# A change to a kernel

A Trainium2 kernel in Tile. Each change is traced through the code before it is run; then its result is given, and at the end why.

## The inputs

The reference program's inputs, by name, type and shape:

~~~text
L0_attn_inputs: float32 [8, 1024, 128]
L0_attn_ln_gamma: float32 [128]
L0_attn_ln_beta: float32 [128]
L0_attn_Wq: float32 [16, 16]
L0_attn_bq: float32 [16]
L0_attn_Wk: float32 [16, 16]
L0_attn_bk: float32 [16]
L0_attn_Wv: float32 [16, 16]
L0_attn_bv: float32 [16]
L0_attn_Wp: float32 [16, 16]
L0_attn_u_bias: float32 [8, 16]
L0_attn_v_bias: float32 [8, 16]
L0_attn_Wo: float32 [128, 128]
L0_attn_bo: float32 [128]
L0_ffn_Wr1: float32 [128, 64]
L0_ffn_br1: float32 [64]
L0_ffn_ln_scale: float32 [64]
L0_ffn_ln_bias: float32 [64]
L0_ffn_Wr2: float32 [64, 8]
L0_ffn_br2: float32 [8]
L0_ffn_W1: float32 [8, 128, 1024]
L0_ffn_b1: float32 [8, 1024]
L0_ffn_W2: float32 [8, 512, 128]
L0_ffn_b2: float32 [8, 128]
~~~

## The kernel

This version passes the check below. Parts that the changes do not touch are left out, as marked.

~~~python
import math
from contextlib import ExitStack
import numpy as np
import concourse.bass as bass
import concourse.bass_types as bass_types
import concourse.tile as tile
from concourse import mybir
from concourse.masks import make_identity
from concourse._compat import with_exitstack
F32 = mybir.dt.float32
BF16 = mybir.dt.bfloat16
I32 = mybir.dt.int32
AF = mybir.ActivationFunctionType
ALU = mybir.AluOpType
AX = mybir.AxisListType
PSUM = bass.MemoryType.PSUM
P = 128
NB, S, D = 8, 1024, 128
H, DH = 8, 16
HG = 4
NG = H // HG
NT = S // P
NTT = NB * NT
QB = 512
NQ = S // QB
TQ = QB // P
NE, FF = 8, 512
NFC = FF // P
DR = 64
BT = 256
HB = BT // P
WBUFS, XBUFS = 4, 7
NPAIR = 2 * NB * S
NBLK = NPAIR // BT + NE - 1
NB_A = NB - 2
# ... lines 36 to 38 left out
REG = NB * S + BT
KB = NB * S // BT
XW = D + 2
WW = 2 * FF + NFC * D + 2 * NFC + 1
SCALE = 1.0 / math.sqrt(D)
BIG = -1.0e30
PBUFS = 3
NRT = 2 * NT
ROUTES = {1: 0, 3: NRT, 5: 2 * NRT, 7: 3 * NRT}
C_PPAD, C_RPAD = 0, 256
C_BM, C_ONE, C_BLK = 768, 776, 777
C_END = 905
def _constants():
# ... lines 52 to 88 left out
    rev = np.tile(NE - np.arange(NE), (P, 1))
# ... lines 90 to 111 left out
def kernel_body(ctx: ExitStack, tc: tile.TileContext, a: dict, out: bass.AP):
# ... lines 113 to 115 left out
    keep = ctx.enter_context(tc.tile_pool(name="keep", bufs=1))
    dram = ctx.enter_context(tc.tile_pool(name="dram", bufs=1, space=bass.MemoryType.DRAM))
    xs = dram.tile([NE * REG + BT, XW], F32, name="xs")
    ys = dram.tile([NPAIR + NB2 * BT, D], F32, name="ys")
    xall = keep.tile([P, NTT, D], F32, name="xall")
    nc.sync.dma_start(xall[:, 0:NT, :], x_v[:, 0:NT, :])
    ident = keep.tile([P, P], F32, name="ident")
    make_identity(nc, ident)
    ones = keep.tile([P, P], F32, name="ones")
    nc.gpsimd.memset(ones, 1.0)
    wr1_sb = keep.tile([P, DR], F32, name="wr1_sb")
    wr2_sb = keep.tile([DR, NE], F32, name="wr2_sb")
    wr2h = keep.tile([DR, NE], F32, name="wr2h")
    lns = keep.tile([DR, 2], F32, name="lns")
    lt = keep.tile([P, P], F32, name="lt")
    rev = keep.tile([P, NE], F32, name="rev")
    rows_bc = keep.tile([P, DR + NE + D], F32, name="rows_bc")
    mv1 = keep.tile([P, NTT, 2], F32, name="mv1")
    mv2 = keep.tile([P, NTT, 2], F32, name="mv2")
    r1 = keep.tile([P, NTT], F32, name="r1")
    offs = keep.tile([P, NE], F32, name="offs")
    dsts = keep.tile([P, NTT, 2], I32, name="dsts")
    zero = keep.tile([P, HB * XW], F32, name="zero")
    onesb = keep.tile([P, P], BF16, name="onesb")
    nc.vector.memset(onesb, 1.0)
    ltb = keep.tile([P, P], BF16, name="ltb")
    wo_p = keep.tile([P, D], F32, name="wo_p")
    rxs = [keep.tile([P, QB], F32, name=f"rx{g}") for g in range(NG)]
    brow = keep.tile([P, 2, NBLK], I32, name="brow")
    yoff = keep.tile([P, NB2, HB], I32, name="yoff")
    base = keep.tile([P, 2, NE], F32, name="base")
    rem_a = keep.tile([P, NE], F32, name="rem_a")
    rk = ctx.enter_context(tc.tile_pool(name="rk", bufs=1))
    rk3 = ctx.enter_context(tc.tile_pool(name="rk3", bufs=3))
    inv = dram.tile([2, P, TQ * HG], F32, name="inv")
    rk2 = ctx.enter_context(tc.tile_pool(name="rk2", bufs=2))
    ps_ms = ctx.enter_context(tc.tile_pool(name="ps_ms", bufs=1, space=PSUM))
    def bank(name):
        return ps_ms.tile([P, QB], F32, name=name, tag="ms")
    outbox, sent, fetched, tails = [], [], [], []
    def apart(these, earlier):
        for i in these:
            for j in earlier:
                tc.declare_no_dep(i, j, reason="other rows")
    def late_scatter(scatter, k, n):
        ins = scatter(k, n).ins
        apart([ins], fetched + tails)
        sent.append(ins)
    def rsqrt(pool, r, var, eps, use=""):
        n = var.shape[1]
        v = pool.tile([P, NRT], F32, name="rs_v", tag=f"rs_v{use}")[:, 0:n]
        s = pool.tile([P, NRT], F32, name="rs_s", tag=f"rs_s{use}")[:, 0:n]
        nc.vector.tensor_scalar(v, var, float(eps), None, ALU.add)
        nc.vector.tensor_scalar(s.bitcast(I32), v.bitcast(I32), 1, None, ALU.logical_shift_right)
        yield -1
        nc.vector.tensor_scalar(r.bitcast(I32), s.bitcast(I32), -1.0, 1597463007.0, ALU.mult, ALU.add)
        yield -1
        for _ in range(3):
            nc.vector.tensor_tensor(s, r, r, ALU.mult)
            nc.vector.scalar_tensor_tensor(s, s, -0.5, v, ALU.mult, ALU.mult)
            yield -1
            nc.vector.scalar_tensor_tensor(r, s, 1.5, r, ALU.add, ALU.mult)
            yield -1
    def moments(pool, mv, src, n):
        st = pool.tile([P, 6], F32, name=f"st_{n}", tag="bnst")
        nc.vector.bn_stats(st, src)
        nc.vector.bn_aggr(mv[:, n, :], st)
    def col(mv, k):
        return mv[:, :, k:k + 1].rearrange("p n o -> p (n o)")
    xs_v = bass_types.dram_disjoint_views(xs, 2 * NTT)
# ... lines 186 to 188 left out
    with ExitStack() as at:
        apk = at.enter_context(tc.tile_pool(name="apk", bufs=2))
        acst = at.enter_context(tc.tile_pool(name="acst", bufs=1))
        sct = [at.enter_context(tc.tile_pool(name=f"ps_s{k}", bufs=1, space=PSUM)) for k in range(6)]
        ps_av = at.enter_context(tc.tile_pool(name="ps_av", bufs=1, space=PSUM))
        gb = acst.tile([P, 2], F32, name="gb")
        blk = acst.tile([P, P], F32, name="blk")
        nc.scalar.dma_start(blk, a["cst"][:, C_BLK:C_BLK + P])
        kus = [acst.tile([P, S], F32, name=f"ku{g}") for g in range(NG)]
        kls = [acst.tile([P, S + 1], F32, name=f"kl{g}") for g in range(NG)]
        for t in kls:
            nc.vector.memset(t[:, S:S + 1], 0.0)
        identb = acst.tile([P, P], BF16, name="identb")
        make_identity(nc, identb)
        mu = acst.tile([P, P + 1], BF16, name="mu")
# ... lines 204 to 206 left out
        wide = acst.tile([P, (2 * TQ - 1) * P], F32, name="wide")
# ... lines 208 to 212 left out
        blkb = acst.tile([P, P], BF16, name="blkb")
# ... lines 214 to 216 left out
        spl = [acst.tile([P, TQ, P], BF16, name=f"spl{k}") for k in range(2)]
        for t in spl:
            nc.vector.memset(t, 0.0)
        wv_p = acst.tile([P, HG, NG, DH], F32, name="wv_p")
        bv = acst.tile([P, 1], F32, name="bv")
        halfs = acst.tile([P, NG], F32, name="halfs")
        vas = [acst.tile([P, NT, HG, 3, DH], F32, name=f"va{k}") for k in range(2)]
# ... lines 224 to 227 left out
        wc = [acst.tile([P, 2, P], F32, name=f"wc{g}") for g in range(NG)]
        bias = [acst.tile([P, 2], F32, name=f"bias{g}") for g in range(NG)]
        with tc.tile_pool(name="setup", bufs=1) as sp:
            cst = sp.tile([P, C_BLK], F32, name="cst")
            nc.scalar.dma_start(cst, a["cst"][:, 0:C_BLK])
            small = sp.tile([DH, 4, DH], F32, name="small")
            for i, n in enumerate(("Wq", "Wk", "Wv", "Wp")):
                nc.scalar.dma_start(small[:, i, :], a[n])
            sb = sp.tile([DH, 3], F32, name="sb")
            for i, n in enumerate(("bq", "bk", "bv")):
                nc.scalar.dma_start(sb[:, i:i + 1], a[n].rearrange("(p o) -> p o", o=1))
            rep = sp.tile([DH, P], F32, name="rep")
            nc.scalar.dma_start(rep, a["rep"])
            uv = sp.tile([P, 2], F32, name="uv")
# ... lines 242 to 245 left out
            row = sp.tile([1, DR + NE + D], F32, name="row")
# ... lines 247 to 271 left out
            rp = sp.tile([P, 67], F32, name="rp")
# ... lines 273 to 279 left out
            def blocks(dst, i, h0, n):
                nc.vector.tensor_tensor(
                    dst,
                    rp[:, DH * i:DH * i + DH].unsqueeze(1).to_broadcast([P, n, DH]),
                    cst[:, C_BM + h0:C_BM + h0 + n].unsqueeze(2).to_broadcast([P, n, DH]),
                    ALU.mult,
                )
            wq_p = [sp.tile([P, HG, 32], F32, name=f"wq_p{g}") for g in range(NG)]
            wk_p = [sp.tile([P, HG, 32], F32, name=f"wk_p{g}") for g in range(NG)]
# ... lines 289 to 293 left out
            wq_b = sp.tile([P, H, DH], F32, name="wq_b")
            blocks(wq_b, 0, 0, H)
            wp_b = sp.tile([P, H, DH], F32, name="wp_b")
# ... lines 297 to 299 left out
            wqT = sp.tile([P, P], F32, name="wqT")
            nc.vector.tensor_copy(wqT, pt[:, 0:P])
            bcol = sp.tile([P, 2], F32, name="bcol")
            nc.vector.tensor_tensor(bcol, uv, rp[:, 64:65].to_broadcast([P, 2]), ALU.add)
            for g in range(NG):
# ... lines 305 to 308 left out
                gm = sp.tile([P, 2, P], F32, name=f"gm{g}")
# ... lines 310 to 320 left out
        ap1 = at.enter_context(tc.tile_pool(name="ap1", bufs=1))
        ap2 = at.enter_context(tc.tile_pool(name="ap2", bufs=2))
        app = at.enter_context(tc.tile_pool(name="app", bufs=PBUFS))
        blocks_ = [(b, g, qc) for b in range(NB) for g in range(NG) for qc in range(NQ)]
        units = [_units(qc) for qc in range(NQ)]
        NU = len(units[0])
        a_units = [("own", TQ - 1)] + [("oth", t) for t in range(TQ)] + [("dia", 0)] + [("own", t) for t in range(TQ - 1)]
        def flat(t):
            return t.rearrange("p j c -> p (j c)")
        def prepare(b):
            sl = slice(b * NT, (b + 1) * NT)
            for n in range(b * NT, (b + 1) * NT):
                moments(rk, mv1, xall[:, n, :], n)
                if n % 2:
                    yield
            var, var2 = col(mv1, 1)[:, sl], rk.tile([P, NT], F32, name=f"var2{b}", tag="var2")
            rb = rk.tile([P, NT], F32, name=f"rb{b}", tag="rb")
            yield from rsqrt(rk, r1[:, sl], var, 1e-5, "p")
            nc.vector.tensor_tensor(var2, r1[:, sl], r1[:, sl], ALU.mult)
            nc.vector.tensor_tensor(var2, var2, var, ALU.mult)
            yield
            yield from rsqrt(rk, rb, var2, 1e-5, "p")
            nc.vector.tensor_tensor(r1[:, sl], r1[:, sl], rb, ALU.mult)
            xn = ap1.tile([P, NT, D], F32, name=f"xn{b}", tag="xn")
            nc.gpsimd.tensor_tensor(xn, xall[:, sl, :], col(mv1, 0)[:, sl].unsqueeze(2).to_broadcast([P, NT, D]), ALU.subtract)
            nc.gpsimd.tensor_tensor(xn, xn, r1[:, sl].unsqueeze(2).to_broadcast([P, NT, D]), ALU.mult)
            yield
            nc.gpsimd.tensor_tensor(xall[:, sl, :], xall[:, sl, :], rows_bc[:, DR + NE:].unsqueeze(1).to_broadcast([P, NT, D]), ALU.add)
            xts[b] = xt = ap1.tile([P, S], F32, name=f"xT{b}", tag="xT")
# ... lines 350 to 356 left out
        def spare(name):
            return ap2.tile([P, 2, TQ, P], F32, name=name, tag="up")[:, 0].rearrange("p t c -> p (t c)")
        def keys(b, g, s):
            u, xt, kl, ku, bs = f"{b}_{g}", xts[b], kls[g], kus[g], bias[g]
            tbs = []
            for hf in range(NQ):
                tb = apk.tile([P, 2, QB], F32, name=f"tb{u}_{hf}", tag="tb")
                nc.sync.dma_start(tb, a["tab"][g][:, :, hf * QB:hf * QB + QB])
                tbs.append(tb)
            yield 8
            z = apk.tile([P, S + 1], F32, name=f"z{u}", tag="z")
            zu = apk.tile([P, S], F32, name=f"zu{u}", tag="zu")
            kt = ap1.tile([P, S], F32, name=f"kt{u}", tag="kt")
            s.update(zs=(z, zu), ks=(kl, ku))
            nc.vector.memset(z[:, S:S + 1], 0.0)
            yield
            for hf in range(NQ):
                c, tb = slice(hf * QB, hf * QB + QB), tbs[hf]
                for k, t in enumerate((z, kt)):
                    yield 0
                    pq = bank(f"pq{u}_{hf}_{k}")
                    nc.tensor.matmul(pq, lhsT=wc[g][:, k, :], rhs=xt[:, c], start=True, stop=True)
                    nc.vector.scalar_tensor_tensor(t[:, c], pq, bs[:, k:k + 1], tb[:, k, :], ALU.add, ALU.mult)
                    yield
                zs = spare(f"zs{u}_{hf}")
                nc.gpsimd.tensor_scalar(zs, kt[:, c], halfs[:, 1:2], None, ALU.mult)
                nc.gpsimd.tensor_tensor(z[:, c], z[:, c], zs, ALU.add)
            for j in range(HG):
                r, e = 32 * j, 32 * j + DH
                nc.sync.dma_start(kl[r:e, 0:S], kt[r:e, :])
                nc.sync.dma_start(ku[r:e, :], kt[r:e, :])
                nc.sync.dma_start(zu[r:e, :], z[r:e, 0:S])
                nc.sync.dma_start(zu[e:r + 32, :], z[e:r + 32, 1:S + 1])
            yield
        def values(b):
            xt, va = xts[b], vas[b % 2]
            vt = ap2.tile([P, S + 1], F32, name=f"vt{b}", tag="vt")
            for g in range(NG):
                state[b, g].update(vt=vt, va=va[:, :, :, g:g + 2, :])
            nc.vector.memset(vt[:, S:S + 1], 0.0)
            for hf in range(NQ):
                c = slice(hf * QB, hf * QB + QB)
                yield 0
                pv = bank(f"pv{b}_{hf}")
                nc.tensor.matmul(pv, lhsT=wv_p.rearrange("p j g d -> p (j g d)"), rhs=xt[:, c], start=True, stop=True)
                nc.scalar.activation(vt[:, c], pv, AF.Identity, bias=bv)
                yield
            for hf in range(NQ):
                yield 0
                pt = bank(f"vt{b}_{hf}")
                for n in range(TQ):
                    k = hf * QB + n * P
                    nc.tensor.transpose(pt[:, n * P:(n + 1) * P], vt[:, k:k + P], ident)
                to = va[:, hf * TQ:(hf + 1) * TQ].rearrange("p n j o d -> p (n j) o d")
                pt_ = pt.rearrange("p (m g d) -> p m g d", g=NG, d=DH)
                for g in range(NG):
                    nc.scalar.copy(to[:, :, 2 * g, :], pt_[:, :, g, :])
                yield
        def band(n):
            b, g, qc = blocks_[n]
            s, q0 = state[b, g], qc * QB
            pd = ap1.tile([P, QB], F32, name=f"pd{n}", tag="pd")
# ... lines 419 to 425 left out
            bs = ap3.tile([P, QB], F32, name=f"bs{n}", tag="bs")
# ... lines 427 to 435 left out
        def scores(k):
            return sct[k].tile([P, QB], F32, name=f"sc{k}", tag=f"sc{k}")
        def pieces_a(n, k):
            qc = blocks_[n][2]
            q0, o0 = qc * QB, (1 - qc) * QB
            kind, t = a_units[k]
            if kind == "dia":
                return [(1, q0 + t * P, q0 + t * P, P, t * P) for t in range(TQ)]
            if kind == "oth":
                return [(1 - qc, q0 + t * P, o0, QB, 0)]
            w = (t + 1) * P
            return [(0, q0 + t * P, q0, w, 0)] + ([(1, q0 + t * P, q0 + w, QB - w, w)] if t < TQ - 1 else [])
        def pieces_b(n, k):
            qc = blocks_[n][2]
            return [(up, kt * P, qc * QB + c0, c1 - c0, c0) for up, kt, c0, c1 in units[qc][k][0]]
# ... lines 451 to 466 left out
        def open_a(n, k):
            kind, t = a_units[k]
            return (kind, blocks_[n][2], t) == ("oth", 0, TQ - 1)
        def greatest(n, k, js, ps):
# ... lines 471 to 475 left out
            for j, p in zip(js, ps):
                if kind == "oth":
                    nc.vector.tensor_reduce(oth[:, t, j:j + 1], p, AX.X, ALU.max)
                else:
                    m0 = (TQ - 1 - t) * P
                    jk = ap1.tile([P, QB], F32, name=f"jk{n}_{k}_{j}", tag="jk")
                    nc.vector.tensor_tensor_reduce(jk, p, wide[:, m0:m0 + QB], 1.0, 3.0 * BIG,
                                                   ALU.add, ALU.max, own[:, t, j:j + 1])
        def copy_up(n, js, i, p, up):
            nc.scalar.copy(up[:, i].rearrange("p t c -> p (t c)"), p)
        def diagonal(n, js, up):
            nc.gpsimd.affine_select(out=up, in_=up, compare_op=ALU.is_ge, fill=BIG, base=-2,
                                    pattern=[[0, len(js)], [0, TQ], [1, P]], channel_multiplier=-1)
            yield
            nc.vector.tensor_reduce(mx[n][:, 3].rearrange("p t j -> p j t")[:, js[0]:js[0] + len(js), :], up, AX.X, ALU.max)
            yield
        def lower(n, j, p, first):
            r = slice(32 * j, 32 * j + 32)
            nc.tensor.matmul(p, lhsT=onesb[r, :], rhs=mts[n][r, :], start=first, stop=not first)
        def power(n, k, js, ps, between):
            if (n, k) not in pxs:
                pxs[n, k] = app.tile([P, HG, QB], F32, name=f"px{n}_{k}", tag="px")
            for j, p in zip(js, ps):
                nc.scalar.activation(pxs[n, k][:, j, :], p, AF.Exp)
                if between:
                    between.pop(0)()
        def cut(n, k):
            px = pxs[n, k]
            for up, c, lo, hi in units[blocks_[n][2]][k][1]:
                w = px[:, :, lo:hi]
                if up == 2:
                    nc.gpsimd.memset(px[0:1, :, lo:hi], 0.0)
                elif up:
                    nc.gpsimd.affine_select(out=w, in_=w, compare_op=ALU.is_ge, fill=0.0, base=c - P - 2 - lo,
                                            pattern=[[0, HG], [-1, hi - lo]], channel_multiplier=1)
                else:
                    nc.gpsimd.affine_select(out=w, in_=w, compare_op=ALU.is_ge, fill=0.0, base=0,
                                            pattern=[[0, HG], [1, hi - lo]], channel_multiplier=-1)
        def shifts(n):
            sp_ = spl[n % 2].rearrange("p t (j x) -> p t j x", x=32)
            most = ap2.tile([P, TQ, HG], F32, name=f"most{n}", tag="most")
# ... lines 517 to 525 left out
            pt = ps_ms.tile([P, QB], BF16, name=f"mt{n}", tag="ms")
            for t in range(TQ):
                nc.tensor.transpose(pt[:, t * P:(t + 1) * P], spl[n % 2][:, t, :], identb)
            mts[n] = ap3.tile([P, QB], BF16, name=f"mT{n}", tag="mT")
            nc.scalar.copy(mts[n], pt)
            yield
        def weigh(n, k, split):
            b, g, qc = blocks_[n]
            va, px = state[b, g]["va"], pxs.pop((n, k))
            if k == 0:
                avs[n] = ps_av.tile([P, QB], F32, name=f"av{n}", tag="av")
# ... lines 537 to 545 left out
        def beside(n):
# ... lines 547 to 551 left out
            eb = ap1.tile([P, QB], F32, name=f"eb{n}", tag="eb")
# ... lines 553 to 559 left out
        def close(n):
            b, g, qc = blocks_[n]
            cx = rk3.tile([P, QB], F32, name=f"cx{n}", tag="cx")
            nc.vector.tensor_tensor(cx, avs.pop(n), ebs.pop(n), ALU.add)
            sm = rk2.tile([P, TQ * HG], F32, name=f"sm{n}", tag="sm")
# ... lines 565 to 568 left out
            rd = rk2.tile([P, TQ * HG], F32, name=f"rd{n}", tag="rd")
# ... lines 570 to 598 left out
        def small(name, shape, u, dt=F32):
            return rk.tile([P] + shape, dt, name=f"{name}{u}", tag=name)
        def route(t0, late):
            u, sl, nt = f"{t0}", slice(t0, t0 + NRT), NRT
            quads = [range(k, k + TQ) for k in range(0, nt, TQ)]
            n_q = len(quads)
            w = [P, TQ, D]
            wh = [P, TQ, DR]
            rw = small("rw", [nt, XW], u)
            r2 = small("r2", [nt], u)
            yield from rsqrt(rk, r2, col(mv2, 1)[:, sl], 1e-5)
            def rows(q):
                qs = slice(t0 + q[0], t0 + q[-1] + 1)
                xn = rw[:, q[0]:q[-1] + 1, 0:D]
                nc.gpsimd.tensor_tensor(xn, xall[:, qs, :], col(mv2, 0)[:, qs].unsqueeze(2).to_broadcast(w), ALU.subtract)
                nc.gpsimd.tensor_tensor(xn, xn, r2[:, q[0]:q[-1] + 1].unsqueeze(2).to_broadcast(w), ALU.mult)
            hs = small("hs", [nt, DR], u)
            mvh = small("mvh", [nt, 2], u)
            xlTs, hTs, ths = {}, {}, {}
            def turned(q):
                pt = bank(f"yt{u}_{q[0]}")
                for i, n in enumerate(q):
                    nc.tensor.transpose(pt[:, i * P:(i + 1) * P], rw[:, n, 0:D], ident)
                xlTs[q] = rk2.tile([P, QB], F32, name=f"xlT{u}_{q[0]}", tag="xlT")
                nc.scalar.copy(xlTs[q], pt)
            def narrowed(q):
                ph = bank(f"ph{u}_{q[0]}")[:, 0:TQ * DR].rearrange("p (n k) -> p n k", k=DR)
                xlT = xlTs.pop(q)
                for i in range(TQ):
                    nc.tensor.matmul(ph[:, i, :], lhsT=xlT[:, i * P:(i + 1) * P], rhs=wr1_sb, start=True, stop=True)
                nc.vector.tensor_tensor(hs[:, q[0]:q[-1] + 1, :], ph, rows_bc[:, 0:DR].unsqueeze(1).to_broadcast(wh), ALU.add)
            rows(quads[0])
            yield
            rows(quads[1])
            yield
            for i in range(n_q + 2):
                if i < n_q:
                    yield 0
                    turned(quads[i])
                    if i + 2 < n_q:
                        rows(quads[i + 2])
                if i >= 2:
                    for n in quads[i - 2][0:2]:
                        moments(rk2, mvh, hs[:, n, :], n)
                yield
                if 1 <= i <= n_q:
                    yield 0
                    narrowed(quads[i - 1])
                if i >= 2:
                    for n in quads[i - 2][2:4]:
                        moments(rk2, mvh, hs[:, n, :], n)
                yield
            rh = small("rh", [nt], u)
            yield from rsqrt(rk, rh, col(mvh, 1), 1e-6)
            lg = small("lg", [nt, NE], u)
            def scaled(q):
                hq = hs[:, q[0]:q[-1] + 1, :]
                nc.gpsimd.tensor_tensor(hq, hq, col(mvh, 0)[:, q[0]:q[-1] + 1].unsqueeze(2).to_broadcast(wh), ALU.subtract)
                nc.gpsimd.tensor_tensor(hq, hq, rh[:, q[0]:q[-1] + 1].unsqueeze(2).to_broadcast(wh), ALU.mult)
            def turned2(q):
                pt = bank(f"ht{u}_{q[0]}")[0:DR, :]
                for i, n in enumerate(q):
                    nc.tensor.transpose(pt[:, i * P:(i + 1) * P], hs[:, n, :], ident)
                hTs[q] = hT = rk2.tile([DR, QB], F32, name=f"hT{u}_{q[0]}", tag="hT")
                if late:
                    nc.scalar.activation(hT, pt, AF.Gelu_apprx_tanh, bias=lns[:, 1:2], scale=lns[:, 0:1])
                    return
                nc.scalar.activation(hT, pt, AF.Identity, bias=lns[:, 1:2], scale=lns[:, 0:1])
                ths[q] = th = rk.tile([DR, QB], F32, name=f"th{u}_{q[0]}", tag="th")
                nc.gpsimd.tensor_tensor(th, hT, hT, ALU.mult)
                nc.gpsimd.tensor_scalar(th, th, 0.044715, 1.0, ALU.mult, ALU.add)
                nc.gpsimd.tensor_tensor(th, th, hT, ALU.mult)
            def logits(q):
                pl = bank(f"pl{u}_{q[0]}")[:, 0:TQ * NE].rearrange("p (n k) -> p n k", k=NE)
                hT = hTs.pop(q)
                for i in range(TQ):
                    nc.tensor.matmul(pl[:, i, :], lhsT=hT[:, i * P:(i + 1) * P], rhs=wr2_sb if late else wr2h, start=True, stop=True)
                nc.vector.tensor_tensor(lg[:, q[0]:q[-1] + 1, :], pl, rows_bc[:, DR:DR + NE].unsqueeze(1).to_broadcast([P, TQ, NE]), ALU.add)
            scaled(quads[0])
            yield
            for i in range(n_q + 2 - late):
                if i < n_q:
                    yield 0
                    turned2(quads[i])
                    if i + 1 < n_q:
                        scaled(quads[i + 1])
                if not late and 1 <= i <= n_q:
                    q = quads[i - 1]
                    nc.vector.scalar_tensor_tensor(hTs[q], ths.pop(q), 1.0, hTs[q], ALU.add, ALU.mult)
                yield
                k = i - 1
                if 0 <= k < n_q:
                    yield 0
                    logits(quads[k])
                if not late and i < n_q:
                    q = quads[i]
                    nc.scalar.activation(ths[q], ths[q], AF.Tanh, scale=0.7978845608028654)
                yield
            def over(t):
                return t.unsqueeze(2).to_broadcast([P, nt, NE])
            ex, tt = small("ex", [nt, NE], u), small("tt", [nt, NE], u)
            ss = [small(f"s{k}", [nt, NE], u) for k in range(2)]
# ... lines 701 to 707 left out
            def first(sel, src, m):
                nc.vector.tensor_reduce(m, src, AX.X, ALU.max)
                nc.vector.tensor_tensor(tt, src, over(m), ALU.is_equal)
                yield
                nc.vector.tensor_tensor(tt, tt, rev.unsqueeze(1).to_broadcast([P, nt, NE]), ALU.mult)
                nc.vector.tensor_reduce(top, tt, AX.X, ALU.max)
                yield
                nc.vector.tensor_tensor(sel, tt, over(top), ALU.is_equal)
                yield
# ... lines 717 to 741 left out
            for k in range(2):
# ... lines 743 to 746 left out
                nc.vector.tensor_copy(slot[:, :, k], top)
            def labels(k):
                nc.gpsimd.tensor_copy(rw[:, :, D:D + 1], ms[k].unsqueeze(2))
                nc.gpsimd.tensor_copy(rw[:, :, D + 1:XW].bitcast(I32), dsts[:, sl, k:k + 1])
            def scatter(k, n):
                return nc.gpsimd.indirect_dma_start(
                    xs_v[2 * (t0 + n) + k], bass.IndirectOffsetOnAxis(ap=slot[:, n, k:k + 1], axis=0), rw[:, n, :], None)
            if late:
                for k in range(2):
                    outbox.append(lambda k=k: labels(k))
                    outbox.extend(lambda k=k, n=n: late_scatter(scatter, k, n) for n in range(nt))
                return
            for k in range(2):
                labels(k)
                yield
                for n in range(nt):
                    scatter(k, n)
                    if n % 2:
                        yield
                if k == 0:
                    for _ in range(3):
                        yield
        def flat_of(tag, name, nb, m):
            t = rk2.tile([P, QB], F32, name=f"{tag}{name}", tag="xlT")
            return t[:, 0:nb * m].rearrange("p (i e) -> p i e", e=m)
        def blocks_of(nb, n, name):
# ... lines 773 to 776 left out
            yield
            nc.vector.tensor_scalar(tri, tri, 0.0, None, ALU.is_ge)
            nc.vector.tensor_tensor(tri, tri, n.unsqueeze(1).to_broadcast([P, m, m]), ALU.mult)
            yield
            ends = small(f"ends{name}", [m], "")
# ... lines 782 to 796 left out
        def tab(name, pattern, base=0, chan=0):
            t = rk.tile([P] + [c for _, c in pattern], F32, name=name, tag=name)
            nc.gpsimd.iota(t, pattern=pattern, base=base, channel_multiplier=chan, allow_small_or_imprecise_dtypes=True)
            return t
        def count(n, c, op, first):
            m = c.shape[1]
            st = rk2.tile([P, QB], F32, name=f"st{first}", tag="xlT")[:, 0:m * KB].rearrange("p (e k) -> p e k", k=KB)
            nc.gpsimd.iota(st, pattern=[[0, m], [BT, KB]], base=first * BT, channel_multiplier=0, allow_small_or_imprecise_dtypes=True)
            yield
            nc.vector.tensor_tensor(st, c.unsqueeze(2).to_broadcast([P, m, KB]), st, op)
            yield
            nc.vector.tensor_reduce(n, st, AX.X, ALU.add)
            yield
# ... lines 810 to 888 left out
        cxs, xts, state, bands, mx, mts, pxs, avs, ebs = {}, {}, {}, {}, {}, {}, {}, {}, {}
        groups = [(b, g) for b in range(NB) for g in range(NG)]
        ap3 = at.enter_context(tc.tile_pool(name="ap3", bufs=2))
        LAG_B, LAG_W = NU + 2, NU + 4
        total = len(blocks_) * NU
        last = total + LAG_W
        never = 2 * last
        side = []
        def add(slot, due, gap, make, *args):
            side.append((2 * slot, due, gap, make, args))
        for m, (b, g) in enumerate(groups):
            state[b, g] = {}
            t0 = 2 * NU * m
            if m > 0:
                if g == 0:
                    add(t0 - 3 * NU - 3, t0 - 9, 1, prepare, b)
                add(t0 - NU - 1, t0 - 2, 1, keys, b, g, state[b, g])
                if g == 0:
                    add(t0 - NU + 7, t0 + 6, 1, values, b)
        for n in range(len(blocks_)):
            t0 = NU * n
            add(t0 + 2, t0 + 6, 3, band, n)
            add(t0 + LAG_B + 2, t0 + LAG_B + 8, 1, beside, n)
        def run(gen):
            for _ in gen:
                pass
        with tc.manual_schedule():
            run(prepare(0))
            run(keys(0, 0, state[0, 0]))
            run(values(0))
            side.sort(key=lambda e: e[0])
            live, routes = [], []
            def aside(h, sparing):
                if routes and not any(e["due"] == never for e in live):
                    live.append(dict(due=never, next=h + 1, gap=1, gate=False, steps=routes.pop(0)))
                while side and side[0][0] <= h:
                    _, due, gap, make, args = side.pop(0)
                    live.append(dict(due=due, next=h, gap=gap, gate=False, steps=make(*args)))
                used = False
                more = 0 if h < 2 * (NU * 4 * NB_A) else 1 if h < 2 * total and not sparing else 3 if h >= 2 * total else 0
                waiting = sum(e["gate"] and e["next"] <= h for e in live)
                for e in sorted(live, key=lambda e: e["due"]):
                    while e["next"] <= h:
                        if e["gate"]:
                            if used or (sparing and waiting < 2 and h // 2 < e["due"] < never):
                                break
                            used, e["gate"] = True, False
                        did = next(e["steps"], "end")
                        if did is None and e["due"] == never and more > 0:
                            more -= 1
                            continue
                        if did == "end":
                            live.remove(e)
                            break
                        if did == 0:
                            e["gate"] = True
                        else:
                            e["next"] = h + (abs(did) if isinstance(did, int) else e["gap"])
            def now(t, lag):
                return divmod(t - lag, NU) if lag <= t < total + lag else None
            free, soon = [0, 1], [2, 3, 4, 5]
            begun = {}
            for t in range(last):
                ua, ub = now(t, 0), now(t, LAG_B)
                if ua and ua[1] == 0:
                    mx[ua[0]] = ap2.tile([P, 4, TQ, HG], F32, name=f"mx{ua[0]}", tag="mx")
                for half in range(2):
# ... lines 956 to 977 left out
                    if ua and a_units[ua[1]][0] == "dia":
                        up = ap2.tile([P, 2, TQ, P], F32, name=f"up{ua[0]}_{half}", tag="up")
# ... lines 980 to 995 left out
                    elif w:
                        run(av)
                        if w[1] == NU - 1:
                            cl = close(w[0])
                            next(cl)
                            live.append(dict(due=t + 8, next=2 * t + 3, gap=2 if t < last - NU else 1, gate=False, steps=cl))
                    if half == 1 and ua and ua[1] == NU - 1:
                        sh = shifts(ua[0])
                        next(sh)
                        live.append(dict(due=0, next=2 * t + 4, gap=1, gate=False, steps=sh))
                    aside(2 * t + half, half == 0)
            late = [e["steps"] for e in sorted(live, key=lambda e: e["due"])]
            assert not side and all(e["due"] < never for e in live)
    ys_v = bass_types.dram_disjoint_views(ys, NBLK * HB)
    wp = ctx.enter_context(tc.tile_pool(name="wp", bufs=WBUFS))
    xp = ctx.enter_context(tc.tile_pool(name="xp", bufs=XBUFS))
    f2 = ctx.enter_context(tc.tile_pool(name="f2", bufs=2))
    f3 = ctx.enter_context(tc.tile_pool(name="f3", bufs=3))
    f5 = ctx.enter_context(tc.tile_pool(name="f5", bufs=5))
    ps_h = ctx.enter_context(tc.tile_pool(name="ps_h", bufs=4, space=PSUM))
    ps_x = ctx.enter_context(tc.tile_pool(name="ps_x", bufs=1, space=PSUM))
    ps_y = ctx.enter_context(tc.tile_pool(name="ps_y", bufs=1, space=PSUM))
    ps_t = ctx.enter_context(tc.tile_pool(name="ps_t", bufs=1, space=PSUM))
    def fetch(to, src, k, i, most, n):
        row = nc.sync.value_load(brow[0:1, k, i:i + 1], min_val=0, max_val=most)
        rows = src[bass.ds(row, n), :]
        if n > P:
            rows = rows.rearrange("(p r) x -> p (r x)", p=P)
        return nc.sync.dma_start(to, rows).ins
    def fetch_rows(i):
        xb = xp.tile([P, HB, XW], F32, name=f"xb{i}", tag="xb")
        ins = fetch(xb.rearrange("p r x -> p (r x)"), xs, 1, i, NE * REG, BT)
        if i < NB1:
            apart([ins], sent + tails)
            fetched.append(ins)
        return xb
    def fetch_weights(i):
        wb = wp.tile([P, WW], F32, name=f"wb{i}", tag="wb")
        fetch(wb, a["wx"], 0, i, (NE - 1) * P, P)
        return wb
    def turn_in(i, xb):
        pt = ps_x.tile([P, BT], F32, name=f"xp{i}", tag="x")
        for k in range(HB):
            nc.tensor.transpose(pt[:, k * P:(k + 1) * P], xb[:, k, 0:D], ident)
        xt = f2.tile([P, BT], F32, name=f"xt{i}", tag="xt")
        nc.vector.tensor_copy(xt, pt)
        return xt
    W2_0, B1_0 = 2 * FF, 2 * FF + NFC * D
    B2_0 = B1_0 + 2 * NFC
    def hidden(i, wb, xt):
        gt = f2.tile([P, NFC, BT], F32, name=f"gt{i}", tag="gt")
        for c in range(NFC):
            ph = ps_h.tile([P, 2, BT], F32, name=f"h{i}_{c}", tag="h")
            nc.tensor.matmul(ph[:, 1, :], lhsT=wb[:, FF + c * P:FF + (c + 1) * P], rhs=xt, start=True, stop=True)
            nc.tensor.matmul(ph[:, 0, :], lhsT=wb[:, c * P:(c + 1) * P], rhs=xt, start=True, stop=True)
            gl = f3.tile([P, BT], F32, name=f"gl{i}_{c}", tag="gl")
            nc.scalar.activation(gl, ph[:, 1, :], AF.Gelu_apprx_tanh, bias=wb[:, B1_0 + NFC + c:B1_0 + NFC + c + 1])
            nc.vector.scalar_tensor_tensor(gt[:, c, :], ph[:, 0, :], wb[:, B1_0 + c:B1_0 + c + 1], gl, ALU.add, ALU.mult)
            beside_experts()
        return gt
    def result(i, wb, xb, gt):
        y = ps_y.tile([P, BT], F32, name=f"y{i}", tag="y")
        for c in range(NFC):
            nc.tensor.matmul(y, lhsT=wb[:, W2_0 + c * D:W2_0 + (c + 1) * D], rhs=gt[:, c, :], start=(c == 0), stop=(c == NFC - 1))
        yb = f2.tile([P, BT], F32, name=f"yb{i}", tag="yb")
        nc.scalar.activation(yb, y, AF.Identity, bias=wb[:, B2_0:B2_0 + 1])
        return i, xb, yb
    def send(i, xb, yb):
        pt = ps_t.tile([P, HB, D], F32, name=f"yp{i}", tag="t")
        for k in range(HB):
            nc.tensor.transpose(pt[:, k, :], yb[:, k * P:(k + 1) * P], ident)
        yo = f5.tile([P, HB, D], F32, name=f"yo{i}", tag="yo")
        nc.vector.tensor_tensor(yo, pt, xb[:, :, D:D + 1].to_broadcast([P, HB, D]), ALU.mult)
        to = f5.tile([P, HB], I32, name=f"to{i}", tag="to")
# ... lines 1070 to 1081 left out
    fin = ctx.enter_context(tc.tile_pool(name="fin", bufs=3))
    FT = NT // 2
    gathered, others = [], []
    def gather(n):
        yk = fin.tile([P, 2, FT, D], F32, name=f"yk{n}", tag="yk")
        for k in range(2):
            r0 = k * NB * S + n * FT * P
            ins = nc.sync.dma_start(yk[:, k], ys[r0:r0 + FT * P, :].rearrange("(n p) e -> p n e", p=P)).ins
            if n < NB_A * NT // FT:
                apart([ins], others)
                gathered.append(ins)
        return yk
    def finish(n, yk, eng):
        sl = slice(n * FT, (n + 1) * FT)
        eng.tensor_tensor(yk[:, 0], yk[:, 0], xall[:, sl, :], ALU.add)
        nc.vector.tensor_tensor(yk[:, 0], yk[:, 0], yk[:, 1], ALU.add)
        nc.scalar.dma_start(out_v[:, sl, :], yk[:, 0])
    def rest():
        for g in late:
            yield from g
        while routes:
            yield from routes.pop(0)
    steps, gate = rest(), [0]
    def beside_experts():
        gate[0] += 1
        if gate[0] > 0:
            did = next(steps, None)
            gate[0] = 0 if did is None else -2 if did == 0 else -2 * did
# ... lines 1110 to 1151 left out
def _expert_rows(w1, w2, b1, b2):
    w1, w2, b1, b2 = (np.asarray(v, np.float32) for v in (w1, w2, b1, b2))
    parts = [
        w1,
        w2.reshape(NE, NFC, P, D).transpose(0, 2, 1, 3).reshape(NE, P, NFC * D),
        b1.reshape(NE, 2 * NFC, P).transpose(0, 2, 1),
        b2[:, :, None],
    ]
    return np.concatenate(parts, axis=2).reshape(NE * P, WW)
_ATTN = ["inputs", "ln_gamma", "ln_beta", "Wq", "bq", "Wk", "bk", "Wv", "bv", "Wp", "u_bias", "v_bias", "Wo", "bo"]
_FFN = ["Wr1", "br1", "ln_scale", "ln_bias", "Wr2", "br2", "W1", "b1", "W2", "b2"]
def kernel(**inputs):
# ... lines 1164 to 1169 left out
    for n, v in given.items():
        v = np.ascontiguousarray(v)
        arrays[f"in_{n}"] = v
        aps[n] = nc.dram_tensor(f"in_{n}", v.shape, mybir.dt.from_np(v.dtype), kind="ExternalInput").ap()
    out = nc.dram_tensor("out_0", (NB, S, D), F32, kind="ExternalOutput").ap()
# ... lines 1175 to 1179 left out
~~~

## The check

Each version is built for the chip and then run in the instruction-level simulator with its race detector on. The run must end, and the outputs must be finite and agree with the reference within bounds. A version can fail by a data race, a semaphore race, a deadlock, NaN or inf, wrong values, a read of memory that it has not written, or a refusal by the build. The simulator fills memory that was never written with NaN and refuses most reads of bytes that still belong to an earlier tile. Tile gives a tile its slot at its first write; tiles of one tag take their slots in the order in which the code first writes them, while other ready work may be reordered; a deadlock over slots is found when the kernel is built.

## Change 1, to the kernel above

~~~diff
--- before.py
+++ after.py
@@ -161,21 +161,21 @@
         ins = scatter(k, n).ins
         apart([ins], fetched + tails)
         sent.append(ins)
-    def rsqrt(pool, r, var, eps, use=""):
+    def rsqrt(eng, pool, r, var, eps, use=""):
         n = var.shape[1]
         v = pool.tile([P, NRT], F32, name="rs_v", tag=f"rs_v{use}")[:, 0:n]
         s = pool.tile([P, NRT], F32, name="rs_s", tag=f"rs_s{use}")[:, 0:n]
         nc.vector.tensor_scalar(v, var, float(eps), None, ALU.add)
         nc.vector.tensor_scalar(s.bitcast(I32), v.bitcast(I32), 1, None, ALU.logical_shift_right)
-        yield -1
+        yield
         nc.vector.tensor_scalar(r.bitcast(I32), s.bitcast(I32), -1.0, 1597463007.0, ALU.mult, ALU.add)
-        yield -1
+        yield
         for _ in range(3):
-            nc.vector.tensor_tensor(s, r, r, ALU.mult)
-            nc.vector.scalar_tensor_tensor(s, s, -0.5, v, ALU.mult, ALU.mult)
-            yield -1
-            nc.vector.scalar_tensor_tensor(r, s, 1.5, r, ALU.add, ALU.mult)
-            yield -1
+            eng.tensor_tensor(s, r, r, ALU.mult)
+            eng.tensor_tensor(s, s, v, ALU.mult)
+            eng.tensor_scalar(s, s, -0.5, 1.5, ALU.mult, ALU.add)
+            eng.tensor_tensor(r, r, s, ALU.mult)
+            yield
     def moments(pool, mv, src, n):
         st = pool.tile([P, 6], F32, name=f"st_{n}", tag="bnst")
         nc.vector.bn_stats(st, src)
@@ -331,21 +331,21 @@
             sl = slice(b * NT, (b + 1) * NT)
             for n in range(b * NT, (b + 1) * NT):
                 moments(rk, mv1, xall[:, n, :], n)
-                if n % 2:
-                    yield
+                yield
             var, var2 = col(mv1, 1)[:, sl], rk.tile([P, NT], F32, name=f"var2{b}", tag="var2")
             rb = rk.tile([P, NT], F32, name=f"rb{b}", tag="rb")
-            yield from rsqrt(rk, r1[:, sl], var, 1e-5, "p")
-            nc.vector.tensor_tensor(var2, r1[:, sl], r1[:, sl], ALU.mult)
-            nc.vector.tensor_tensor(var2, var2, var, ALU.mult)
-            yield
-            yield from rsqrt(rk, rb, var2, 1e-5, "p")
-            nc.vector.tensor_tensor(r1[:, sl], r1[:, sl], rb, ALU.mult)
+            eng = nc.gpsimd if b else nc.vector
+            yield from rsqrt(eng, rk, r1[:, sl], var, 1e-5, "p")
+            eng.tensor_tensor(var2, r1[:, sl], r1[:, sl], ALU.mult)
+            eng.tensor_tensor(var2, var2, var, ALU.mult)
+            yield
+            yield from rsqrt(eng, rk, rb, var2, 1e-5, "p")
+            eng.tensor_tensor(r1[:, sl], r1[:, sl], rb, ALU.mult)
             xn = ap1.tile([P, NT, D], F32, name=f"xn{b}", tag="xn")
             nc.gpsimd.tensor_tensor(xn, xall[:, sl, :], col(mv1, 0)[:, sl].unsqueeze(2).to_broadcast([P, NT, D]), ALU.subtract)
             nc.gpsimd.tensor_tensor(xn, xn, r1[:, sl].unsqueeze(2).to_broadcast([P, NT, D]), ALU.mult)
             yield
-            nc.gpsimd.tensor_tensor(xall[:, sl, :], xall[:, sl, :], rows_bc[:, DR + NE:].unsqueeze(1).to_broadcast([P, NT, D]), ALU.add)
+            yield 2
             xts[b] = xt = ap1.tile([P, S], F32, name=f"xT{b}", tag="xT")
             for hf in range(NQ):
                 yield 0
@@ -354,6 +354,8 @@
                     nc.tensor.transpose(pt[:, n * P:(n + 1) * P], xn[:, hf * TQ + n, :], ident)
                 nc.scalar.activation(xt[:, hf * QB:(hf + 1) * QB], pt, AF.Identity, bias=gb[:, 1:2], scale=gb[:, 0:1])
                 yield
+            nc.gpsimd.tensor_tensor(xall[:, sl, :], xall[:, sl, :], rows_bc[:, DR + NE:].unsqueeze(1).to_broadcast([P, NT, D]), ALU.add)
+            yield
         def spare(name):
             return ap2.tile([P, 2, TQ, P], F32, name=name, tag="up")[:, 0].rearrange("p t c -> p (t c)")
         def keys(b, g, s):
@@ -606,7 +608,8 @@
             wh = [P, TQ, DR]
             rw = small("rw", [nt, XW], u)
             r2 = small("r2", [nt], u)
-            yield from rsqrt(rk, r2, col(mv2, 1)[:, sl], 1e-5)
+            eng = nc.vector if late else nc.gpsimd
+            yield from rsqrt(eng, rk, r2, col(mv2, 1)[:, sl], 1e-5)
             def rows(q):
                 qs = slice(t0 + q[0], t0 + q[-1] + 1)
                 xn = rw[:, q[0]:q[-1] + 1, 0:D]
@@ -632,24 +635,22 @@
             rows(quads[1])
             yield
             for i in range(n_q + 2):
-                if i < n_q:
-                    yield 0
-                    turned(quads[i])
-                    if i + 2 < n_q:
-                        rows(quads[i + 2])
-                if i >= 2:
-                    for n in quads[i - 2][0:2]:
+                for k in range(4):
+                    if k == 0 and i < n_q:
+                        yield 0
+                        turned(quads[i])
+                        if i + 2 < n_q:
+                            rows(quads[i + 2])
+                    if k == 2 and 1 <= i <= n_q:
+                        yield 0
+                        narrowed(quads[i - 1])
+                    if i >= 2:
+                        n = quads[i - 2][k]
                         moments(rk2, mvh, hs[:, n, :], n)
-                yield
-                if 1 <= i <= n_q:
-                    yield 0
-                    narrowed(quads[i - 1])
-                if i >= 2:
-                    for n in quads[i - 2][2:4]:
-                        moments(rk2, mvh, hs[:, n, :], n)
-                yield
+                    if k % 2 == 0 or i >= 2:
+                        yield
             rh = small("rh", [nt], u)
-            yield from rsqrt(rk, rh, col(mvh, 1), 1e-6)
+            yield from rsqrt(eng, rk, rh, col(mvh, 1), 1e-6)
             lg = small("lg", [nt, NE], u)
             def scaled(q):
                 hq = hs[:, q[0]:q[-1] + 1, :]
@@ -676,15 +677,19 @@
                 nc.vector.tensor_tensor(lg[:, q[0]:q[-1] + 1, :], pl, rows_bc[:, DR:DR + NE].unsqueeze(1).to_broadcast([P, TQ, NE]), ALU.add)
             scaled(quads[0])
             yield
+            scaled(quads[1])
+            yield
             for i in range(n_q + 2 - late):
                 if i < n_q:
                     yield 0
+                    if i + 2 < n_q:
+                        scaled(quads[i + 2])
                     turned2(quads[i])
-                    if i + 1 < n_q:
-                        scaled(quads[i + 1])
                 if not late and 1 <= i <= n_q:
                     q = quads[i - 1]
-                    nc.vector.scalar_tensor_tensor(hTs[q], ths.pop(q), 1.0, hTs[q], ALU.add, ALU.mult)
+                    th = ths.pop(q)
+                    nc.gpsimd.tensor_scalar(th, th, 1.0, None, ALU.add)
+                    nc.gpsimd.tensor_tensor(hTs[q], th, hTs[q], ALU.mult)
                 yield
                 k = i - 1
                 if 0 <= k < n_q:
@@ -756,16 +761,16 @@
                     outbox.append(lambda k=k: labels(k))
                     outbox.extend(lambda k=k, n=n: late_scatter(scatter, k, n) for n in range(nt))
                 return
-            for k in range(2):
-                labels(k)
-                yield
-                for n in range(nt):
-                    scatter(k, n)
-                    if n % 2:
+            def scatters():
+                for k in range(2):
+                    labels(k)
+                    yield
+                    for n in range(nt):
+                        scatter(k, n)
                         yield
-                if k == 0:
-                    for _ in range(3):
-                        yield
+                    if k == 0:
+                        yield 3
+            leaving.append(scatters())
         def flat_of(tag, name, nb, m):
             t = rk2.tile([P, QB], F32, name=f"{tag}{name}", tag="xlT")
             return t[:, 0:nb * m].rearrange("p (i e) -> p i e", e=m)
@@ -901,8 +906,8 @@
             t0 = 2 * NU * m
             if m > 0:
                 if g == 0:
-                    add(t0 - 3 * NU - 3, t0 - 9, 1, prepare, b)
-                add(t0 - NU - 1, t0 - 2, 1, keys, b, g, state[b, g])
+                    add(t0 - 3 * NU - 6, t0 - 9, 1, prepare, b)
+                add(t0 - NU - 1, t0 - 2 * NU, 1, keys, b, g, state[b, g])
                 if g == 0:
                     add(t0 - NU + 7, t0 + 6, 1, values, b)
         for n in range(len(blocks_)):
@@ -917,10 +922,12 @@
             run(keys(0, 0, state[0, 0]))
             run(values(0))
             side.sort(key=lambda e: e[0])
-            live, routes = [], []
+            live, routes, leaving = [], [], []
             def aside(h, sparing):
                 if routes and not any(e["due"] == never for e in live):
                     live.append(dict(due=never, next=h + 1, gap=1, gate=False, steps=routes.pop(0)))
+                while leaving:
+                    live.append(dict(due=never - 1, next=h + 1, gap=1, gate=False, steps=leaving.pop(0)))
                 while side and side[0][0] <= h:
                     _, due, gap, make, args = side.pop(0)
                     live.append(dict(due=due, next=h, gap=gap, gate=False, steps=make(*args)))
@@ -934,7 +941,7 @@
                                 break
                             used, e["gate"] = True, False
                         did = next(e["steps"], "end")
-                        if did is None and e["due"] == never and more > 0:
+                        if did is None and e["due"] >= never - 1 and more > 0:
                             more -= 1
                             continue
                         if did == "end":
@@ -1005,7 +1012,7 @@
                         live.append(dict(due=0, next=2 * t + 4, gap=1, gate=False, steps=sh))
                     aside(2 * t + half, half == 0)
             late = [e["steps"] for e in sorted(live, key=lambda e: e["due"])]
-            assert not side and all(e["due"] < never for e in live)
+            assert not side and all(e["due"] < never - 1 for e in live)
     ys_v = bass_types.dram_disjoint_views(ys, NBLK * HB)
     wp = ctx.enter_context(tc.tile_pool(name="wp", bufs=WBUFS))
     xp = ctx.enter_context(tc.tile_pool(name="xp", bufs=XBUFS))
~~~

### Trace

**Step 1, the diff in order.**
- `rsqrt` gains `eng`. The Newton steps move to `eng`; tags `rs_v*` and `rs_s*` stay.
- `prepare` yields once per tile, uses gpsimd for b > 0, and moves the `xall` bias add behind the transposes.
- `route` picks gpsimd unless `late`.
- The first `route` loop is recast over k = 0..3.
- In the second loop `scaled` runs two quads ahead. The `ths`/`hTs` product moves from `nc.vector` to `nc.gpsimd` (tags `th` in `rk`, `hT` in `rk2`).
- The scatters go into a separate generator, `scatters`, which reads `rw` and `slot`.
- Start slots, dues, the `more` test and the final assert change.

**Step 2, the arithmetic of `rsqrt`.** Before: s = -0.5·r²·v, then r = (s + 1.5)·r. After: s = r²; s = s·v; s = -0.5·s + 1.5; r = r·s. The value is the same up to rounding. The shift and the magic constant stay on `nc.vector`. All operands given to gpsimd are SBUF tiles (`rk`, `keep`), so the ban on PSUM operands is not met. The VectorE writes precede the gpsimd reads on the same tiles, and Tile puts the semaphores between them.

**Step 3, `prepare`.** Does the later bias add disturb a reader? `moments` and the subtraction into `xn` read unbiased `xall` and are traced earlier. The add is still the last statement of the same generator. For b = 0 `run(prepare(0))` exhausts it. For b > 0 the start is t0 - 3·NU - 6. `a_units` has 1 + 4 + 1 + 3 = 9 entries, so with NU = 9 that is t0 - 33, or 46 half slots before `t0 - NU - 1`, where `keys` starts. The yields count 8 + 5 + 1 + 5 + 1, then a gap of 2, then two gated halves and the end: about 27, plus whatever the gate costs. `xts[b]` is set in time.

**Step 4, first `route` loop.** n_q = 16 / 4 = 4, so i runs 0..5. At i = 0, k = 0 does `turned(quads[0])` and `rows(quads[2])`. At i = 1, `turned(quads[1])`, then at k = 2 `narrowed(quads[0])`. At i = 2, k = 0 does `turned(quads[2])` and `moments` of quad 0 tile 0; the `hs` rows of quad 0 were written at i = 1. At i = 5 the four tiles of quad 3 are reduced, and `narrowed(quads[3])` ran at i = 4. Each of the 16 `mvh` entries is written once. The `xlT` tag has two slots: xlT of quad 2 comes after `narrowed(quads[0])`. Nothing is read early.

**Step 5, `scaled` ahead.** Quads 0 and 1 run before the loop. i = 0 calls `scaled(quads[2])`, i = 1 calls `scaled(quads[3])`, and i = 2 calls none. Each quad is scaled once and before its `turned2`, which closes the double-scaling question.

**Step 6, the `th` slot.** `rk` is opened with `bufs=1`, and every quad uses `tag="th"`, so all four `th` tiles share one slot. The trips of a non-late route give this order on GpSimd:
- i = 0: `scaled(quads[2])`, then in `turned2(quads[0])` three gpsimd operations on th0, the first being `nc.gpsimd.tensor_tensor(th, hT, hT, ALU.mult)`. ACT then runs Tanh on th0.
- i = 1: `scaled(quads[3])`, then `turned2(quads[1])`. Its first gpsimd operation writes th1 and needs the single slot. After it come the two further operations on th1, then `nc.gpsimd.tensor_scalar(th, th, 1.0, None, ALU.add)` on th0 and `nc.gpsimd.tensor_tensor(hTs[q], th, hTs[q], ALU.mult)`, the last reader of th0.

How did this work before? The last reader of th0 was `nc.vector.scalar_tensor_tensor(hTs[q], ths.pop(q), ...)`, also traced after th1's write but on VectorE. GpSimd stood at th1, VectorE went on once Tanh was done, read th0 and freed the slot. The wait crossed engines and had an end.

Now both sit on GpSimd. th1's first write waits for th0's release. That release needs the product, which stands behind th1's write in the same instruction stream. The Trainium skill states that GpSimd's queue is strict FIFO per Q7 core, so nothing behind a waiting instruction overtakes it.

**Step 7, can the builder reorder the two?** The non-late routes are driven by `aside`, inside `with tc.manual_schedule():`. Its name, and the hand-placed half slots, point to an engine order equal to the traced one. A priority scheduler could place the ready operations on th0 ahead of th1's unready write, and the cycle would vanish. No printed line settles which rule holds. Under traced order the cycle is met at the first non-late route, i = 1. The yields do not help: with or without one, th1's write stays traced before the two th0 operations.

**Step 8, `hT` slots.** `rk2` has two. hT2 is written at i = 2 by ACT. hT0's last reader is `logits(quads[0])` at i = 1, k = 0, on PE. That is traced earlier, so no cycle arises here.

**Step 9, the scatters.** `rw` and `slot` are single-slot too (`small` uses `rk`). With the scatters split off, the next route can start while they are pending, and `rows(quads[0])` of that route writes a new `rw` on GpSimd. The scatters need 2·(1 + 16) yields plus a gap of 3, about 37 half slots; a following route reaches `rows` after about 5. If a route were queued already, the same kind of same-engine cycle would arise. `ROUTES` is keyed 1, 3, 5, 7, so routes come two batches apart: 8 blocks of 9 units, 144 half slots. The printed steps of a route plus 37 appear to fit, though the lines that push routes (in `close`) are left out. This is a smaller risk. The changed assert with `never - 1` needs the third route's scatters finished by `last`; the `more` budget of 3 near the end helps.

**Step 10, dues.** `keys` gets due t0 - 2·NU, which precedes its start. The due enters only the sort and the gate test `h // 2 < e["due"]`, so it makes `keys` more urgent and breaks nothing. `never - 1` still sorts behind ordinary work, and the gate is not used by `scatters`.

**Step 11, weighing.** Arithmetic, engines and first reads hold. The fault met first is the `th` slot: one buffer, whose next writer stands before the previous tile's last reader on the same engine. Under a manual order this should be reported as a deadlock over slots at build time. The doubt that remains is whether the builder reorders around it. If it does, the version most likely passes.

Verdict before the run: it deadlocks (chance of passing: 27 in 100).

### Result

The version deadlocked.

~~~text
DeadlockException: Deadlock detected!
Tile th0_4_6870 (needed by I-6871, InstTensorTensor from kernel.py::669) is waiting for a slot of tag 'th' of pool 'rk' (bufs=1); all of that tag's slots are held by th0_0_6770.
If the tiles on a line above must be live at the same time, raise bufs= for their tag or give some of them another tag.
  line 1182, in kernel: with tile.TileContext(nc) as tc:
~~~

## Trying a fix

Step 6 found this fault: `th0_4_6870` is its th1, the tile of route 0's second quad, first written at line 669; the holder `th0_0_6770` is its th0. The product on GpSimd has to be traced before `turned2(quads[i])`, which needs no second slot.

~~~diff
--- before.py
+++ after.py
@@ -681,4 +681,9 @@
             yield
             for i in range(n_q + 2 - late):
+                if not late and 1 <= i <= n_q:
+                    q = quads[i - 1]
+                    th = ths.pop(q)
+                    nc.gpsimd.tensor_scalar(th, th, 1.0, None, ALU.add)
+                    nc.gpsimd.tensor_tensor(hTs[q], th, hTs[q], ALU.mult)
                 if i < n_q:
                     yield 0
@@ -686,9 +691,4 @@
                         scaled(quads[i + 2])
                     turned2(quads[i])
-                if not late and 1 <= i <= n_q:
-                    q = quads[i - 1]
-                    th = ths.pop(q)
-                    nc.gpsimd.tensor_scalar(th, th, 1.0, None, ALU.add)
-                    nc.gpsimd.tensor_tensor(hTs[q], th, hTs[q], ALU.mult)
                 yield
                 k = i - 1
~~~

Each `th` now meets its last reader on GpSimd before the next quad's first write. Tanh stands one trip earlier on ScalarE, and `logits` still follows the product, so no wait turns back. The patch adds no tile and no bytes. What remains is step 9: the detached scatters read the single `rw` slot, and a route that starts before they end would deadlock. The estimate of 144 half slots makes that unlikely, though left-out lines set it. Chance of passing: 80 in 100.

The patched version passed the check.

The run confirms the order of reader and writer; the patched version was not run on a chip. The patch cures the fault and keeps the change. It gives up an overlap: GpSimd now takes the product, which needs Tanh, before `scaled(quads[i + 2])` and the next square. Placing the product between `scaled` and `turned2(quads[i])` would also put the reader before that write, but that order was not run.

## Why change 1 failed

The rule comes from the message, the code and the patched run: under `tc.manual_schedule()` the builder did not move the product on th0 ahead of th1's write, traced earlier on GpSimd, so a tile's last reader may not stand behind the write that needs its slot there. Before the change the reader was `nc.vector.scalar_tensor_tensor(hTs[q], ths.pop(q), ...)`. It too was traced later, but VectorE could run it while GpSimd waited.

On a chip. The build stops while the instructions are being ordered, so no program exists and nothing reaches a chip.

The trace in hindsight. Step 6 decided it and has the real cause. False: step 3, "The add is still the last statement": before the change it preceded `xts[b] = xt`; now only a `yield` follows it. Step 3, "about 27": 20 + 2 + 2 + 1 = 25 half slots before gate waits. Step 10, "enters only the sort and the gate test": `due` is also compared with `never` and `never - 1` and in the assert, harmlessly for `keys`. Step 7 inferred the builder's ordering from a name and the hand-placed half slots; the deadlock supports traced order. Step 9's risk, resting partly on the left-out `close`, is in the patched version too, whose pass shows that it does not bite.

To carry over. When the last reader of a tile moves to the engine that first writes the tile taking over its slot (with one slot, the tag's next tile), check under a manual schedule that the reader is traced before that write.
